# A change to a kernel

A Trainium2 kernel in raw Bass. Each change is traced through the code before it is run; then its result is given, and at the end why.

## The inputs

From the reference program:

~~~python
kernel_name = 'mk_adaln_d2_jaxref_r8_4ce3cd'
~~~

The reference program's inputs, by name, type and shape:

~~~text
L0_attn_x: float32 [1, 2048, 256]
L0_attn_slope_rate: float32 [16, 1, 1]
L0_attn_W_qkvu: float32 [1024, 256]
L0_attn_W_out: float32 [256, 256]
L0_ffn_w_gate_router: float32 [8, 256]
L0_ffn_w_gate_proj: float32 [8, 96, 256]
L0_ffn_w_up_proj: float32 [8, 96, 256]
L0_ffn_w_down_proj: float32 [8, 256, 96]
L0_c: float32 [1, 256]
L0_wmod: float32 [256, 1536]
L1_attn_W_K: float32 [16, 128, 256]
L1_attn_W_Q: float32 [16, 128, 256]
L1_attn_W_V: float32 [16, 128, 256]
L1_attn_W_O: float32 [256, 2048]
L1_ffn_gate_w: float32 [8, 256]
L1_ffn_base_gate_up: float32 [256, 1408]
L1_ffn_base_down: float32 [704, 256]
L1_ffn_expert_gate_up: float32 [8, 256, 1408]
L1_ffn_expert_down: float32 [8, 704, 256]
L1_c: float32 [1, 256]
L1_wmod: float32 [256, 1536]
~~~

## The kernel

This version passes the check below. Parts that the changes do not touch are left out, as marked.

~~~python
from contextlib import ExitStack
import concourse.bass as bass
from concourse import mybir
F32 = mybir.dt.float32
F32R = mybir.dt.float32r
I32 = mybir.dt.int32
ALU = mybir.AluOpType
ACT = mybir.ActivationFunctionType
AX = mybir.AxisListType
P = 128
LN_EPS = 1e-5
RMS_EPS = 1e-6
LEAST_GATE = 0.25
MASKED = -1e10
LOWEST = -3.0e38
class Turn:
    def __init__(self):
        self.fixed, self.round = 0, None
    def at(self):
        return self.fixed if self.round is None else self.fixed + self.round
    def next(self):
        at = self.at()
        self.fixed += 1
        return at
    def enter(self, i, per):
        self.round, self.start, self.per = i * per, self.fixed, per
    def leave(self, rounds):
        assert self.fixed == self.start + self.per, (self.fixed, self.start, self.per)
        self.fixed, self.round = self.start + self.per * rounds, None
def wait(eng, sem, value):
    if isinstance(value, int) and value <= 0:
        return
    eng.wait_ge(sem, value)
def two_blocks(nc, x_in, slope, w_qk, w_kvu, w_out0, router0, gu0, down0, c0, wmod0,
               w_k, w_q, w_v, w_o, router1, gu1, down1, c1, wmod1, out, stop=9):
    S, D = x_in.shape
    NT = S // P
    KB = D // P
    CH = 512
    NC_ = S // CH
    TC = CH // P
    H0 = slope.shape[0]
    D0 = D // H0
    STRIP = 32
    HG = P // STRIP
    G0 = H0 // HG
    H1, _, DH = w_k.shape
    E = router0.shape[1]
    ctx = ExitStack()
    with ctx:
        def sem(name):
            return ctx.enter_context(nc.semaphore(name))
        def sb(name, shape, dt=F32, where=ctx):
            return where.enter_context(nc.sbuf_tensor(name, shape, dt))
        bank = [ctx.enter_context(nc.psum_tensor(f"bank{n}", [P, 512], F32)) for n in range(8)]
        WORK, SIDE = 4, 4
# ... lines 57 to 72 left out
        def norm_buffers(where, tag):
            return (sb(f"xhat{tag}", [P, 2 * TC, D], where=where), sb(f"hf{tag}", [P, 4, CH], where=where))
# ... lines 75 to 125 left out
        F_L = [down0.shape[1], down1.shape[1]]
        FT = -(-F_L[1] // P)
        FMAX = F_L[1]
# ... lines 129 to 134 left out
        HID = 8
# ... lines 136 to 158 left out
        SLOT = 4
        def row_width(q, r):
            return (q * TC + r + 1) * P
        def row_start(q, r):
            return sum(row_width(NC_ - 2 + q % 2, a) + SLOT for a in range(r))
        prob = [sb(f"prob{n}", [P, row_start(n, TC)], where=st) for n in range(2)]
        PTR = 4
# ... lines 166 to 179 left out
        nmax = sb("nmax", [P, NC_, TC], where=st)
# ... lines 181 to 198 left out
        n_lo = [sem(f"n_lo{n}") for n in range(4)]
# ... lines 200 to 231 left out
        s_full = sem("s_full")
        s_free = sem("s_free")
        s_hi = sem("s_hi")
        s_row = sem("s_row")
        s_exp = sem("s_exp")
# ... lines 237 to 239 left out
        s_z = sem("s_z")
# ... lines 241 to 245 left out
        def mo(n):
            return ((xhat, hf), (xhat_m, hf_m), (xhat_s, hf_s), (xhat_m, hf_m))[n]
        XD = [1 + NT * a for a in (1, gu0.shape[0], H1, gu1.shape[0])]
        A_EXPS = H0 + G0 + 2
        A_BASE = 2 * 2 + NC_ * KB
        A_WORK = 2 * G0 + 6 * TC
        S_RING = 3
        HEAD_WORK = 2 * NC_ + TC * sum(range(1, NC_ + 1)) + NT // 2
        PAIR_WORK = NT // 2 + 2 * HEAD_WORK
        PAIR_SPLIT, PAIR_LOADS = 10, 7 * 16
        HEAD_PT = sum(TC * (q + 1) for q in range(NC_))
        Z_BANK = 7
        ORDER = [("K", 0, 0), ("Q", 0, 0), ("Q", 0, 1), ("V", 0, 0), ("S", 0, 0), ("Q", 0, 2), ("S", 0, 1),
                 ("Q", 0, 3), ("T", 0, 0), ("S", 0, 2), ("O", 0, 0), ("T", 0, 1), ("S", 0, 3), ("O", 0, 1),
                 ("T", 0, 2), ("K", 1, 0), ("Q", 1, 0), ("Q", 1, 1), ("O", 0, 2), ("T", 0, 3),
                 ("S", 1, 0), ("Q", 1, 2), ("O", 0, 3), ("S", 1, 1), ("Q", 1, 3),
                 ("T", 1, 0), ("S", 1, 2), ("O", 1, 0), ("T", 1, 1), ("S", 1, 3), ("O", 1, 1),
                 ("T", 1, 2), ("O", 1, 2), ("T", 1, 3), ("O", 1, 3)]
        ROWS_BY = {}
        for what, j, q in ORDER:
            if what == "S":
                ROWS_BY[j, q] = TC * (len(ROWS_BY) + 1)
        def work_of(what, q):
            return {"K": NC_, "Q": 1, "V": NT // 2, "S": TC * (q + 1), "T": 0, "O": TC // 2}[what]
        def work_behind(n):
            return sum(work_of(what, q) for what, _, q in ORDER[:n])
        assert work_behind(len(ORDER)) == PAIR_WORK and PAIR_WORK % S_RING == 0 and 2 * HEAD_PT % 4 == 0
        m_tiles = [[(f * P, min(P, F - f * P)) for f in range(-(-F // P))] for F in F_L]
        m_count = [gu0.shape[0], gu1.shape[0]]
        m_base = [A_BASE + NC_ * A_WORK + NC_ * KB]
        m_base.append(m_base[0] + m_count[0] * 2 * len(m_tiles[0]) * NC_ + 2 * NC_ * KB)
        @block.sync
        def _(sp):
            sp.dma_start(cin[:, :], c0).then_inc(c_loaded, 16)
            sp.dma_start(wmod[:, :, :], wmod0.rearrange("(k p) n -> p k n", p=P)).then_inc(wmod_loaded, 16)
            for c in range(NC_):
                sp.dma_start(x[:, c * TC:(c + 1) * TC, :],
                             x_in[c * CH:(c + 1) * CH, :].rearrange("(t p) d -> p t d", p=P)).then_inc(x_loaded[c], 16)
            sp.dma_start(nslope[:, :], slope.rearrange("h a b -> (a b) h").to_broadcast([P, H0])).then_inc(a_loaded[3], 16)
            with nc.allow_non_contiguous_dma(reason="one slope for each strip"):
                for r in range(HG):
                    sp.dma_start(nslope_s[r * STRIP:(r + 1) * STRIP, :],
                                 slope[r::HG].rearrange("h a b -> (a b) h").to_broadcast([STRIP, G0])).then_inc(a_loaded[4], 16)
            sp.dma_start(wqk[:, :, :], w_qk.rearrange("(k p) n -> p k n", p=P)).then_inc(a_loaded[0], 16)
            sp.dma_start(wkvu[:, :, :], w_kvu.rearrange("(k p) n -> p k n", p=P)).then_inc(a_loaded[1], 16)
            sp.dma_start(wo0[:, :, :], w_out0.rearrange("(k p) n -> p k n", p=P)).then_inc(a_loaded[2], 16)
            sp.wait_ge(mod_step, 5)
            sp.dma_start(cin[:, :], c1).then_inc(c_loaded, 16)
            sp.dma_start(wmod[:, :, :], wmod1.rearrange("(k p) n -> p k n", p=P)).then_inc(wmod_loaded, 16)
            def load_expert(n, e, before, before_dn):
                gu, dn, F = (gu0, gu1)[n], (down0, down1)[n], F_L[n]
                wait(sp, m_raw[n], before)
                sp.dma_start(mgu[:, :, 0:2 * F], gu[bass.ds(e, 1), :, :].rearrange("a (k p) f -> p (a k) f", p=P)).then_inc(m_gu[n], 16)
                wait(sp, m_raw[n], before_dn)
                full = F // P
                if full:
                    sp.dma_start(mdn[:, 0:full, :], dn[bass.ds(e, 1), 0:full * P, :].rearrange("a (f p) d -> p (a f) d", p=P)).then_inc(m_dn[n], 16)
                sp.dma_start(mdn[0:F - full * P, full, :], dn[bass.ds(e, 1), full * P:F, :].rearrange("a p d -> (a p) d")).then_inc(m_dn[n], 16)
            def mixture(n):
                router = (router0, router1)[n]
                sp.wait_ge(x_done[2 * n], XD[2 * n])
                sp.dma_start(rt[:, :, :], router.rearrange("(k p) e -> p k e", p=P)).then_inc(m_rt[n], 16)
                sp.wait_ge(n_lo[2 * n + 1], NC_ * KB)
                load_expert(n, 0, 0, 0)
                rounds = (m_count[n] - 1) // 2
                with sp.Fori(0, rounds) as i:
                    for half in range(2):
                        load_expert(n, 2 * i + half + 1, i * 10 + 5 * half + 2, i * 10 + 5 * half + 5)
                if m_count[n] - 2 * rounds == 2:
                    load_expert(n, m_count[n] - 1, 10 * rounds + 2, 10 * rounds + 5)
            if stop >= 1:
                mixture(0)
            if stop >= 2:
                sp.wait_ge(x_done[1], XD[1])
                def load_pair(i):
                    for j in range(2):
                        for a, w in enumerate((w_k, w_q)):
                            sp.dma_start(wkq[:, :, (2 * j + a) * DH:(2 * j + a + 1) * DH],
                                         w[bass.ds(2 * i + j, 1), :, :].rearrange("a (k p) h -> p (a k) h", p=P)).then_inc(s_w, 16)
                        sp.dma_start(wv[:, :, j * DH:(j + 1) * DH],
                                     w_v[bass.ds(2 * i + j, 1), :, :].rearrange("a (k p) h -> p (a k) h", p=P)).then_inc(s_w, 16)
                    sp.dma_start(wo[:, :, :], w_o[bass.ds(2 * i, 2), :, :].rearrange("a p d -> p a d")).then_inc(s_w, 16)
                load_pair(0)
                with sp.Fori(0, H1 // 2 - 1) as i:
                    sp.wait_ge(s_split, i * PAIR_SPLIT + PAIR_SPLIT)
                    load_pair(i + 1)
            if stop >= 3:
                mixture(1)
            last = min(stop, 3)
            sp.wait_ge(x_done[last], XD[last])
            for c in range(NC_):
                sp.dma_start(out[c * CH:(c + 1) * CH, :].rearrange("(t p) d -> p t d", p=P),
                             x[:, c * TC:(c + 1) * TC, :]).then_inc(stored, 16)
            sp.wait_ge(stored, 16 * NC_)
        @block.gpsimd
        def _(pool):
            def rounded(out_, in_):
                ones_ = one[:, :].rearrange("p (a b) -> p a b", a=1).to_broadcast(list(in_.shape))
                return pool.tensor_tensor(out_, in_, ones_, ALU.mult)
# ... lines 345 to 391 left out
            with pool.Fori(0, NC_) as i:
                pool.wait_ge(n_lo[0], KB * i + KB)
                pool.wait_ge(work_full, A_BASE + i * A_WORK)
                for k in range(KB):
# ... lines 396 to 414 left out
            def mixture(n):
# ... lines 416 to 430 left out
                T = m_count[n]
# ... lines 432 to 444 left out
            if stop >= 2:
                pool.wait_ge(x_done[1], XD[1])
                pool.memset(negmask[:, :], 0.0).then_inc(s_neg, 1)
                pool.wait_ge(s_neg, 1)
                pool.affine_select(out=negmask[:, :], in_=negmask[:, :], compare_op=ALU.is_ge, fill=MASKED,
                                   base=0, pattern=[[-1, P]], channel_multiplier=1).then_inc(s_neg, 1)
                after = {(what, j, q): work_behind(n + 1) for n, (what, j, q) in enumerate(ORDER)}
                def split_pair(pair, used):
                    at = pair * PAIR_SPLIT
                    pool.wait_ge(s_w, pair * PAIR_LOADS + PAIR_LOADS)
                    def split(hi, lo, raw, step):
                        rounded(hi, raw).then_inc(s_split, 1)
                        pool.wait_ge(s_split, at + step + 1)
                        pool.tensor_tensor(lo, raw, hi.bitcast(F32), ALU.subtract).then_inc(s_split, 1)
                    used(after["V", 0, 0])
                    split(wv_hi[:, :, :], wv_lo[:, :, :], wv[:, :, :], 0)
                    for j in range(2):
                        used(after["Q", j, NC_ - 1])
                        c = slice(2 * j * DH, (2 * j + 2) * DH)
                        split(wkq_hi[:, :, c], wkq_lo[:, :, c], wkq[:, :, c], 2 + 2 * j)
                    for j in range(2):
                        pool.tensor_tensor(wo[:, j, :], wo[:, j, :], gates[1][:, 0, :], ALU.mult).then_inc(s_split, 1)
                    pool.wait_ge(s_split, at + 8)
                    used(PAIR_WORK)
                    split(wo_hi[:, :, :], wo_lo[:, :, :], wo[:, :, :], 8)
                split_pair(0, lambda work: None)
                with pool.Fori(0, H1 // 2 - 1) as i:
                    split_pair(i + 1, lambda work: pool.wait_ge(s_full, i * PAIR_WORK + work))
            if stop >= 3:
                mixture(1)
        @block.vector
        def _(dve):
            work = Turn()
            for n in range(2):
# ... lines 479 to 494 left out
                dve.tensor_scalar(gsgn[:, :, :], g, 0.0, 2.0, ALU.is_ge, ALU.mult).then_inc(mod_step, 1)
                dve.scalar_tensor_tensor(gabs[:, :, :], g, -1.0, g, ALU.mult, ALU.max).then_inc(mod_step, 1)
                dve.wait_ge(mod_step, 5 * n + 3)
                dve.tensor_scalar(gabs[:, :, :], gabs[:, :, :], LEAST_GATE, None, ALU.max).then_inc(mod_step, 1)
                dve.wait_ge(mod_step, 5 * n + 4)
                dve.scalar_tensor_tensor(g, gsgn[:, :, :], -1.0, gabs[:, :, :], ALU.add, ALU.mult).then_inc(mod_step, 1)
            def norm(n):
                xh, hfb = mo(n)
                layer, v = n // 2, 2 * (n % 2)
                if n:
                    dve.wait_ge(x_done[n - 1], XD[n - 1])
                for t in range(NT):
                    if n == 0 and t % TC == 0:
                        dve.wait_ge(x_loaded[t // TC], 16)
                    dve.bn_stats(stats[:, t, :], x[:, t, :]).then_inc(n_step[n], 1)
                dve.wait_ge(n_step[n], NT)
                dve.tensor_tensor(msum[:, :], stats[:, :, 1], stats[:, :, 4], ALU.add).then_inc(n_step[n], 1)
                dve.tensor_tensor(mdif[:, :], stats[:, :, 1], stats[:, :, 4], ALU.subtract).then_inc(n_step[n], 1)
                dve.tensor_tensor(vsum[:, :], stats[:, :, 2], stats[:, :, 5], ALU.add).then_inc(n_step[n], 1)
                dve.wait_ge(n_step[n], NT + 3)
                dve.tensor_tensor(mdif[:, :], mdif[:, :], mdif[:, :], ALU.mult).then_inc(n_step[n], 1)
                dve.tensor_scalar(msum[:, :], msum[:, :], 0.5, None, ALU.mult).then_inc(n_step[n], 1)
                dve.wait_ge(n_step[n], NT + 4)
                dve.scalar_tensor_tensor(vsum[:, :], mdif[:, :], D / 4, vsum[:, :], ALU.mult, ALU.add).then_inc(n_step[n], 1)
                dve.wait_ge(n_std[n], 1)
                dve.reciprocal(rstd[:, :], rstd[:, :]).then_inc(n_step[n], 1)
                dve.wait_ge(n_step[n], NT + 7)
                first = work.at()
                lo_of = lambda u: (h_lo[:, u % KB, u // KB * CH:(u // KB + 1) * CH], h_hi[:, u % KB, u // KB * CH:(u // KB + 1) * CH])
                def lo_part(u):
                    lo, hi = lo_of(u)
                    dve.wait_ge(n_hi[n], u + 1)
                    dve.tensor_tensor(lo, hfb[:, u % 4, :], hi.bitcast(F32), ALU.subtract).then_inc(n_lo[n], 1)
                def turned(c):
                    for k in range(KB):
                        u, at = c * KB + k, work.next()
                        dve.wait_ge(work_full, at + 1)
                        dve.tensor_scalar(hfb[:, u % 4, :], bank[at % WORK][:, :], cols[layer][:, v + 1, k:k + 1],
                                          cols[layer][:, v, k:k + 1], ALU.mult, ALU.add).then_inc(work_free, 1)
                        if u >= 1:
                            lo_part(u - 1)
                for c in range(NC_):
                    if c >= 2:
                        dve.wait_ge(work_full, first + KB * (c - 1))
                    for t in range(c * TC, (c + 1) * TC):
                        dve.tensor_scalar(xh[:, t % (2 * TC), :], x[:, t, :], msum[:, t:t + 1], rstd[:, t:t + 1],
                                          ALU.subtract, ALU.mult).then_inc(n_xhat[n], 1)
                    if c >= 1:
                        turned(c - 1)
                turned(NC_ - 1)
                lo_part(NC_ * KB - 1)
            def tables():
                dve.wait_ge(consts, 8)
                dve.tensor_copy(lag[:, :], lag_i[:, :]).then_inc(a_tab, 1)
                dve.tensor_copy(rowf[:, :], rowi[:, :]).then_inc(a_tab, 1)
                dve.tensor_copy(endf[:, :], endi[:, :]).then_inc(a_tab, 1)
                dve.wait_ge(a_loaded[3], 16)
                dve.tensor_scalar(nslope[:, :], nslope[:, :], -1.0, None, ALU.mult).then_inc(a_tab, 1)
                dve.wait_ge(a_loaded[4], 16 * HG)
                dve.tensor_scalar(nslope_s[:, :], nslope_s[:, :], -1.0, None, ALU.mult).then_inc(a_tab, 1)
                dve.wait_ge(a_tab, 5)
                dve.tensor_scalar(lag[:, :], lag[:, :], 0.0, None, ALU.max).then_inc(a_tab, 1)
            def linear_attention():
                dve.wait_ge(a_exp, A_EXPS)
# ... lines 559 to 569 left out
                    def by_token(t):
                        at = work.next()
                        dve.wait_ge(a_ks, token(t) + 1)
                        dve.tensor_tensor(kd[:, t % 2, :, 0:D0], ksil[:, t % 2, :].rearrange("p (h d) -> p h d", d=D0),
                                          kdec[:, :].rearrange("p (h a) -> p h a", a=1).to_broadcast([P, H0, D0]), ALU.mult).then_inc(a_kd, 1)
                        dve.tensor_copy(vt[:, t % 2, :], bank[(work.fixed - 1) % WORK][:, D:2 * D]).then_inc(work_free, 1)
                        work.next()
                        dve.wait_ge(work_full, at + 2)
                        dve.tensor_copy(ut[:, t % 2, :], bank[(work.fixed - 1) % WORK][:, 0:D]).then_inc(work_free, 1)
                    def out_lo(t):
                        at = work.next()
                        dve.wait_ge(a_ohi, token(t) + 1)
                        dve.tensor_tensor(oT_lo[:, t, :], bank[(work.fixed - 1) % WORK][:, 0:D], oT_hi[:, t, :].bitcast(F32),
                                          ALU.subtract).then_inc(work_free, 1)
# ... lines 584 to 621 left out
            def mixture(n):
# ... lines 623 to 625 left out
                def done(ins):
                    step[0] += 1
                    ins.then_inc(m_top[n], 1)
                    dve.wait_ge(m_top[n], step[0])
                done(dve.tensor_copy(rt_hi[:, :, :], rt[:, :, :]))
                done(dve.tensor_tensor(rt_lo[:, :, :], rt[:, :, :], rt_hi[:, :, :].bitcast(F32), ALU.subtract))
# ... lines 632 to 656 left out
                        def lo_part():
                            u = lo.next()
                            w = tiles[f_of[0]][1]
                            f_of[0] += 1
                            dve.wait_ge(m_hi[n], u + 1)
                            s = (lo.fixed - 1) % HID
                            dve.tensor_tensor(hid_lo[0:w, s, :], hid[0:w, (lo.fixed - 1) % 2, :], hid_hi[0:w, s, :].bitcast(F32),
                                              ALU.subtract).then_inc(m_lo[n], 1)
# ... lines 665 to 701 left out
            def softmax_attention():
# ... lines 703 to 706 left out
                exps = Turn()
                dve.memset(rinv[:, :, :], 0.0).then_inc(s_free, S_RING)
                dve.memset(spare[:, :], 0.0).then_inc(x_done[2], 1)
                dve.wait_ge(s_neg, 2)
                def projected(lo, hi, scale=None):
                    u, b = work_s.next(), bank[(work_s.fixed - 1) % S_RING]
                    dve.wait_ge(s_hi, his.next() + 1)
                    src = b[:, :]
                    if len(lo.shape) == 3:
                        src = src.rearrange("p (t h) -> p t h", t=2)
                    if scale is None:
                        dve.tensor_tensor(lo, src, hi.bitcast(F32), ALU.subtract).then_inc(s_free, 1)
                    else:
                        dve.scalar_tensor_tensor(lo, src, scale, hi.bitcast(F32), ALU.mult, ALU.subtract).then_inc(s_free, 1)
                def keys(j, q):
                    for c in range(NC_):
                        projected(KT_lo[:, c * CH:(c + 1) * CH], KT_hi[:, c * CH:(c + 1) * CH])
                def queries(j, q):
                    projected(QT_lo[:, q % 2, :], QT_hi[:, q % 2, :], DH ** -0.5)
                def values(j, q):
                    for t in range(0, NT, 2):
                        projected(V_lo[:, t:t + 2, :], V_hi[:, t:t + 2, :])
                def scores(j, q):
                    p = prob[q % 2]
                    for r in range(TC):
                        at0, width = row_start(q, r), row_width(q, r)
                        for c in range(q + 1):
                            u, b = work_s.next(), bank[(work_s.fixed - 1) % S_RING]
                            dve.wait_ge(s_full, u + 1)
                            n = CH if c < q else r * P
                            if n:
                                ins = dve.tensor_scalar(p[:, at0 + c * CH:at0 + c * CH + n], b[:, 0:n], 1.0, LOWEST, ALU.mult, ALU.max,
                                                        accum_out=p[:, at0 + width + c:at0 + width + c + 1])
                            if c < q:
                                ins.then_inc(s_free, 1)
                            else:
                                dve.tensor_tensor(p[:, at0 + width - P:at0 + width], b[:, n:n + P], negmask[:, :], ALU.add).then_inc(s_free, 1)
                        dve.wait_ge(s_free, u + 1 + S_RING)
                        rows.next()
                        dve.tensor_reduce(nmax[:, q, r:r + 1], p[:, at0 + width - P:at0 + width + q + (r > 0)], AX.X, ALU.max,
                                          negate=True).then_inc(s_row, 1)
                def turned(j, q):
                    for kt in range(TC * (q + 1)):
                        r0 = max(0, kt - TC * q) * P
                        u = pt.next()
                        s = (pt.fixed - 1) % 4
                        dve.wait_ge(s_phi, u + 1)
                        dve.tensor_tensor(pT_lo[:, s, r0:CH], bank[S_RING + s][:, r0:CH], pT_hi[:, s, r0:CH].bitcast(F32),
                                          ALU.subtract).then_inc(s_plo, 1)
                    dve.wait_ge(s_zhi, z.next() + 1)
                    dve.tensor_tensor(zT_lo[:, :], bank[Z_BANK][:, :], zT_hi[:, :].bitcast(F32), ALU.subtract).then_inc(s_zlo, 1)
                def outputs(j, q):
                    e = exps.next()
                    dve.wait_ge(s_exp, ROWS_BY[j, q] + rounds_rows())
                    dve.reciprocal(rinv[:, q, :], rsum[:, q, :]).then_inc(s_inv, 1)
                    dve.wait_ge(s_inv, e + 1)
                    dve.wait_ge(x_done[2], added.at() + 1)
                    for t in range(TC):
                        if t % 2 == 0:
                            u = work_s.next()
                            dve.wait_ge(s_full, u + 1)
                            b = bank[(work_s.fixed - 1) % S_RING]
                        k = q * TC + t
                        ins = dve.scalar_tensor_tensor(x[:, k, :], b[:, t % 2 * D:(t % 2 + 1) * D], rinv[:, q, t:t + 1], x[:, k, :],
                                                       ALU.mult, ALU.add)
                        added.next()
                        ins.then_inc(x_done[2], 1)
                        if t % 2:
                            dve.wait_ge(x_done[2], added.at() + 1)
                            dve.memset(spare[:, :], 0.0).then_inc(s_free, 1)
                steps = {"K": keys, "Q": queries, "V": values, "S": scores, "T": turned, "O": outputs}
                with dve.Fori(0, H1 // 2) as i:
                    rounds_rows = lambda: i * (2 * NT)
                    work_s.enter(i, PAIR_WORK)
                    for turn, per in ((pt, 2 * HEAD_PT), (added, 2 * NT), (rows, 2 * NT), (z, 2 * NC_),
                                      (his, NT // 2 + 4 * NC_), (exps, 2 * NC_)):
                        turn.enter(i, per)
                    for what, j, q in ORDER:
                        steps[what](j, q)
                for turn in (work_s, pt, added, rows, z, his, exps):
                    turn.leave(H1 // 2)
            tables()
# ... lines 789 to 800 left out
        def _(act):
# ... lines 802 to 808 left out
            def norm(n):
                _, hfb = mo(n)
                act.wait_ge(n_step[n], NT + 6)
                act.activation(rstd[:, :], vsum[:, :], ACT.Sqrt, scale=1.0 / D, bias=eps_ln[:, :]).then_inc(n_std[n], 1)
                for u in range(NC_ * KB):
                    at = work.next()
                    act.wait_ge(work_free, at + 1)
                    act.activation(h_hi[:, u % KB, u // KB * CH:(u // KB + 1) * CH], hfb[:, u % 4, :], ACT.Copy).then_inc(n_hi[n], 1)
            def tables():
                act.wait_ge(a_tab, 6)
                for g in range(G0):
                    for r in range(HG):
                        h = g * HG + r
                        act.activation(decay[:, r, g, :], lag[:, :], ACT.Exp, scale=nslope[:, h:h + 1]).then_inc(a_exp, 1)
                for g in range(G0):
                    act.activation(qdec[:, g, :], rowf[:, :], ACT.Exp, scale=nslope_s[:, g:g + 1]).then_inc(a_exp, 1)
                act.activation(kdec[:, :], nslope[:, :], ACT.Exp, scale=endf[:, :]).then_inc(a_exp, 1)
                act.activation(bdec[:, :], nslope_s[:, :], ACT.Exp, scale=float(P)).then_inc(a_exp, 1)
# ... lines 827 to 835 left out
                    def by_token(t):
                        at = work.next()
                        act.wait_ge(work_full, at + 1)
                        act.activation(ksil[:, t % 2, :], bank[(work.fixed - 1) % WORK][:, 0:D], ACT.Silu).then_inc(a_ks, 1)
                        work.next()
                    def out_hi(t):
                        at = work.next()
                        act.wait_ge(work_full, at + 1)
                        act.activation(oT_hi[:, t, :], bank[(work.fixed - 1) % WORK][:, 0:D], ACT.Copy).then_inc(a_ohi, 1)
# ... lines 845 to 868 left out
                        def hi_part(f, at):
                            w = tiles[f][1]
                            hi.next()
                            act.wait_ge(work_free, at + 2)
                            act.activation(hid_hi[0:w, (hi.fixed - 1) % HID, :], hid[0:w, (hi.fixed - 1) % 2, :],
                                           ACT.Copy).then_inc(m_hi[n], 1)
# ... lines 875 to 897 left out
            def softmax_attention():
                work_s, pt, z, rows = Turn(), Turn(), Turn(), Turn()
                def projected(hi, scale=1.0):
                    u, b = work_s.next(), bank[(work_s.fixed - 1) % S_RING]
                    src = b[:, :]
                    if len(hi.shape) == 3:
                        src = src.rearrange("p (t h) -> p t h", t=2)
                    act.wait_ge(s_full, u + 1)
                    act.activation(hi, src, ACT.Copy, scale=scale).then_inc(s_hi, 1)
                def keys(j, q):
                    for c in range(NC_):
                        projected(KT_hi[:, c * CH:(c + 1) * CH])
                def queries(j, q):
                    projected(QT_hi[:, q % 2, :], DH ** -0.5)
                def values(j, q):
                    for t in range(0, NT, 2):
                        projected(V_hi[:, t:t + 2, :])
                def scores(j, q):
                    for r in range(TC):
                        at0, width = row_start(q, r), row_width(q, r)
                        work_s.fixed += q + 1
                        act.wait_ge(s_row, rows.next() + 1)
                        act.activation(prob[q % 2][:, at0:at0 + width], prob[q % 2][:, at0:at0 + width], ACT.Exp,
                                       bias=nmax[:, q, r:r + 1], accum_out=rsum[:, q, r:r + 1]).then_inc(s_exp, 1)
                def turned(j, q):
                    for kt in range(TC * (q + 1)):
                        r0 = max(0, kt - TC * q) * P
                        u = pt.next()
                        s = (pt.fixed - 1) % 4
                        act.wait_ge(s_pt, u + 1)
                        act.activation(pT_hi[:, s, r0:CH], bank[S_RING + s][:, r0:CH], ACT.Copy).then_inc(s_phi, 1)
                    act.wait_ge(s_z, z.next() + 1)
                    act.activation(zT_hi[:, :], bank[Z_BANK][:, :], ACT.Copy).then_inc(s_zhi, 1)
                def outputs(j, q):
                    work_s.fixed += TC // 2
                steps = {"K": keys, "Q": queries, "V": values, "S": scores, "T": turned, "O": outputs}
                with act.Fori(0, H1 // 2) as i:
                    for turn, per in ((work_s, PAIR_WORK), (pt, 2 * HEAD_PT), (z, 2 * NC_), (rows, 2 * NT)):
                        turn.enter(i, per)
                    for what, j, q in ORDER:
                        steps[what](j, q)
                for turn in (work_s, pt, z, rows):
                    turn.leave(H1 // 2)
            tables()
# ... lines 942 to 953 left out
        def _(pe):
            work = Turn()
            def work_bank():
                at = work.next()
                wait(pe, work_free, at + 1 - WORK)
                return bank[(work.fixed - 1) % WORK]
            def three(dst, lhs, rhs, first, last):
                for a, b in ((0, 0), (0, 1), (1, 0)):
                    ins = pe.matmul(dst, lhs[a], rhs[b], start=first and (a, b) == (0, 0),
                                    stop=last and (a, b) == (1, 0), skip_group_check=True)
                return ins
# ... lines 965 to 982 left out
            def norm(n):
                xh, _ = mo(n)
                for c in range(NC_):
                    pe.wait_ge(n_xhat[n], (c + 1) * TC)
                    for k in range(KB):
                        b = work_bank()
                        for t in range(TC):
                            ins = pe.transpose(b[:, t * P:(t + 1) * P], xh[:, (c * TC + t) % (2 * TC), k * P:(k + 1) * P], ident[:, :])
                        ins.then_inc(work_full, 1)
# ... lines 992 to 1007 left out
                    def by_token(t):
                        for c0_, c1_ in ((0, 2 * D), (2 * D, 3 * D)):
                            b = work_bank()
                            for k in range(KB):
                                ins = three(b[:, 0:c1_ - c0_], [h[:, k, t * P:(t + 1) * P] for h in hc],
                                            [w[:, k, c0_:c1_] for w in (wkvu_hi, wkvu_lo)], k == 0, k == KB - 1)
                            ins.then_inc(work_full, 1)
                        return work.at()
                    def turn_out(t, gated):
                        b = work_bank()
                        pe.wait_ge(work_free, gated + 1)
                        for k in range(KB):
                            ins = pe.transpose(b[:, k * P:(k + 1) * P], ou[:, t % 2, k * P:(k + 1) * P], ident[:, :])
                        ins.then_inc(work_full, 1)
                        return work.at()
# ... lines 1023 to 1067 left out
            def mixture(n):
# ... lines 1069 to 1071 left out
                pe.wait_ge(m_top[n], 2)
                pe.wait_ge(n_lo[2 * n + 1], NC_ * KB)
                for t in range(NT):
                    for k in range(KB):
# ... lines 1076 to 1119 left out
            def softmax_attention():
                work_s, pt, z, rows = Turn(), Turn(), Turn(), Turn()
                h = (h_hi, h_lo)
                pe.wait_ge(n_lo[2], NC_ * KB)
                key_at, query_at, value_at, rows_at, z_at = {}, {}, {}, {}, {}
                def ring():
                    at = work_s.next()
                    pe.wait_ge(s_free, at + 1)
                    return bank[(work_s.fixed - 1) % S_RING]
                def read(at):
                    pe.wait_ge(s_free, at + 1 + S_RING)
                def keys(j, q):
                    pe.wait_ge(s_split, rounds_of(PAIR_SPLIT) + 4 + 2 * j)
                    for c in range(NC_):
                        b = ring()
                        for k in range(KB):
                            ins = three(b[:, :], [w[:, k, 2 * j * DH:(2 * j + 1) * DH] for w in (wkq_hi, wkq_lo)],
                                        [a[:, k, c * CH:(c + 1) * CH] for a in h], k == 0, k == KB - 1)
                        ins.then_inc(s_full, 1)
                def queries(j, q):
                    b = ring()
                    query_at[j, q] = work_s.at() - 1
                    for k in range(KB):
                        ins = three(b[:, :], [w[:, k, (2 * j + 1) * DH:(2 * j + 2) * DH] for w in (wkq_hi, wkq_lo)],
                                    [a[:, k, q * CH:(q + 1) * CH] for a in h], k == 0, k == KB - 1)
                    ins.then_inc(s_full, 1)
                def values(j, q):
                    pe.wait_ge(s_split, rounds_of(PAIR_SPLIT) + 2)
                    for t in range(NT):
                        if t % 2 == 0:
                            b = ring()
                        for k in range(KB):
                            ins = three(b[:, t % 2 * 2 * DH:(t % 2 + 1) * 2 * DH], [a[:, k, t * P:(t + 1) * P] for a in h],
                                        [w[:, k, :] for w in (wv_hi, wv_lo)], t % 2 == 0 and k == 0, k == KB - 1)
                        if t % 2:
                            ins.then_inc(s_full, 1)
                    value_at[0] = work_s.at() - 1
                def scores(j, q):
                    read(query_at[j, q])
                    for r in range(TC):
                        for c in range(q + 1):
                            b = ring()
                            n = CH if c < q else (r + 1) * P
                            three(b[:, 0:n], [a[:, q % 2, r * P:(r + 1) * P] for a in (QT_hi, QT_lo)],
                                  [a[:, c * CH:c * CH + n] for a in (KT_hi, KT_lo)], True, True).then_inc(s_full, 1)
                        rows.next()
                        rows_at[j, q, r] = rows.at()
                def turn(j, q, kt, s):
                    p = prob[q % 2]
                    for r in range(max(0, kt - TC * q), TC):
                        if kt == 0:
                            pe.wait_ge(s_exp, rows_at[j, q, r])
                        at0 = row_start(q, r) + kt * P
                        ins = pe.transpose(bank[S_RING + s][:, r * P:(r + 1) * P], p[:, at0:at0 + P], ident[:, :])
                    ins.then_inc(s_pt, 1)
                def turned(j, q):
                    count, ahead = TC * (q + 1), 3
                    first = pt.fixed
                    for kt in range(min(ahead, count)):
                        turn(j, q, kt, (first + kt) % 4)
                    if q == 0:
                        read(value_at[0])
                    for kt in range(count):
                        s, r0 = (first + kt) % 4, max(0, kt - TC * q) * P
                        pe.wait_ge(s_plo, pt.next() + 1)
                        ins = three(bank[Z_BANK][:, r0:CH], [a[:, kt, j * DH:(j + 1) * DH] for a in (V_hi, V_lo)],
                                    [a[:, s, r0:CH] for a in (pT_hi, pT_lo)], kt == 0, kt == count - 1)
                        if kt + ahead < count:
                            turn(j, q, kt + ahead, (first + kt + ahead) % 4)
                    ins.then_inc(s_z, 1)
                    z.next()
                    z_at[j, q] = z.at()
                def outputs(j, q):
                    if j == 0 and q == 0:
                        pe.wait_ge(s_split, rounds_of(PAIR_SPLIT) + PAIR_SPLIT)
                    for t in range(TC):
                        if t % 2 == 0:
                            b = ring()
                        if t == 0:
                            pe.wait_ge(s_zlo, z_at[j, q])
                        ins = three(b[:, t % 2 * D:(t % 2 + 1) * D], [a[:, t * P:(t + 1) * P] for a in (zT_hi, zT_lo)],
                                    [w[:, j, :] for w in (wo_hi, wo_lo)], t % 2 == 0, True)
                        if t % 2:
                            ins.then_inc(s_full, 1)
                steps = {"K": keys, "Q": queries, "V": values, "S": scores, "T": turned, "O": outputs}
                with pe.Fori(0, H1 // 2) as i:
                    rounds_of = lambda per: i * per
                    for turn_, per in ((work_s, PAIR_WORK), (pt, 2 * HEAD_PT), (z, 2 * NC_), (rows, 2 * NT)):
                        turn_.enter(i, per)
                    for what, j, q in ORDER:
                        steps[what](j, q)
                for turn_ in (work_s, pt, z, rows):
                    turn_.leave(H1 // 2)
            norm(0)
# ... lines 1214 to 1225 left out
    def a(name):
        return np.asarray(inputs[name])
# ... lines 1228 to 1251 left out
def kernel(**inputs):
# ... lines 1253 to 1257 left out
    for name, a in arrays_of(inputs).items():
        arrays[f"in_{name}_dram"] = a
        args.append(nc.dram_tensor(f"in_{name}_dram", a.shape, mybir.dt.from_np(a.dtype), kind="ExternalInput").ap())
    shape = arrays["in_x_dram"].shape
    args.append(nc.dram_tensor("out_0_dram", shape, F32, kind="ExternalOutput").ap())
# ... lines 1263 to 1266 left out
~~~

## The check

Each version is built for the chip and then run in the instruction-level simulator with its race detector on. The run must end, and the outputs must be finite and agree with the reference within bounds. A version can fail by a data race, a semaphore race, a deadlock, NaN or inf, wrong values, a read of memory that it has not written, or a refusal by the build. The simulator fills memory that was never written with NaN and refuses most reads of bytes that still belong to an earlier tile.

## Change 1, to the kernel above

~~~diff
--- before.py
+++ after.py
@@ -255,21 +255,38 @@
         PAIR_SPLIT, PAIR_LOADS = 10, 7 * 16
         HEAD_PT = sum(TC * (q + 1) for q in range(NC_))
         Z_BANK = 7
-        ORDER = [("K", 0, 0), ("Q", 0, 0), ("Q", 0, 1), ("V", 0, 0), ("S", 0, 0), ("Q", 0, 2), ("S", 0, 1),
-                 ("Q", 0, 3), ("T", 0, 0), ("S", 0, 2), ("O", 0, 0), ("T", 0, 1), ("S", 0, 3), ("O", 0, 1),
-                 ("T", 0, 2), ("K", 1, 0), ("Q", 1, 0), ("Q", 1, 1), ("O", 0, 2), ("T", 0, 3),
-                 ("S", 1, 0), ("Q", 1, 2), ("O", 0, 3), ("S", 1, 1), ("Q", 1, 3),
-                 ("T", 1, 0), ("S", 1, 2), ("O", 1, 0), ("T", 1, 1), ("S", 1, 3), ("O", 1, 1),
-                 ("T", 1, 2), ("O", 1, 2), ("T", 1, 3), ("O", 1, 3)]
+        ORDER = [[("K", 0, 0)], [("Q", 0, 0)], [("Q", 0, 1)],
+                 [("V", 0, 0), ("S", 0, 0)], [("Q", 0, 2)], [("S", 0, 1)], [("Q", 0, 3)],
+                 [("T", 0, 0), ("S", 0, 2)], [("O", 0, 0)],
+                 [("T", 0, 1), ("S", 0, 3)], [("K", 1, 0)], [("O", 0, 1)], [("Q", 1, 0)], [("Q", 1, 1)],
+                 [("T", 0, 2), ("S", 1, 0)], [("Q", 1, 2)], [("O", 0, 2)],
+                 [("T", 0, 3), ("S", 1, 1)], [("Q", 1, 3)], [("O", 0, 3)],
+                 [("T", 1, 0), ("S", 1, 2)], [("O", 1, 0)],
+                 [("T", 1, 1), ("S", 1, 3)], [("O", 1, 1)],
+                 [("T", 1, 2)], [("O", 1, 2)], [("T", 1, 3)], [("O", 1, 3)]]
+        IN_ORDER = [step for line in ORDER for step in line]
+        AHEAD = 3
+        def parts_of(what, q):
+            return {"T": TC * (q + 1), "S": TC * (q + 1), "V": NT // 2}.get(what, 1)
+        def take(steps, line):
+            runs = [(steps[what](j, q), parts_of(what, q)) for what, j, q in line]
+            most = max(n for _, n in runs)
+            for p in range(most):
+                for run, n in runs:
+                    for _ in range((p + 1) * n // most - p * n // most):
+                        next(run)
+            for run, _ in runs:
+                for _ in run:
+                    pass
         ROWS_BY = {}
-        for what, j, q in ORDER:
+        for what, j, q in IN_ORDER:
             if what == "S":
                 ROWS_BY[j, q] = TC * (len(ROWS_BY) + 1)
         def work_of(what, q):
             return {"K": NC_, "Q": 1, "V": NT // 2, "S": TC * (q + 1), "T": 0, "O": TC // 2}[what]
         def work_behind(n):
-            return sum(work_of(what, q) for what, _, q in ORDER[:n])
-        assert work_behind(len(ORDER)) == PAIR_WORK and PAIR_WORK % S_RING == 0 and 2 * HEAD_PT % 4 == 0
+            return sum(work_of(what, q) for what, _, q in IN_ORDER[:n])
+        assert work_behind(len(IN_ORDER)) == PAIR_WORK and PAIR_WORK % S_RING == 0 and 2 * HEAD_PT % 4 == 0
         m_tiles = [[(f * P, min(P, F - f * P)) for f in range(-(-F // P))] for F in F_L]
         m_count = [gu0.shape[0], gu1.shape[0]]
         m_base = [A_BASE + NC_ * A_WORK + NC_ * KB]
@@ -305,7 +322,6 @@
                 router = (router0, router1)[n]
                 sp.wait_ge(x_done[2 * n], XD[2 * n])
                 sp.dma_start(rt[:, :, :], router.rearrange("(k p) e -> p k e", p=P)).then_inc(m_rt[n], 16)
-                sp.wait_ge(n_lo[2 * n + 1], NC_ * KB)
                 load_expert(n, 0, 0, 0)
                 rounds = (m_count[n] - 1) // 2
                 with sp.Fori(0, rounds) as i:
@@ -448,7 +464,7 @@
                 pool.wait_ge(s_neg, 1)
                 pool.affine_select(out=negmask[:, :], in_=negmask[:, :], compare_op=ALU.is_ge, fill=MASKED,
                                    base=0, pattern=[[-1, P]], channel_multiplier=1).then_inc(s_neg, 1)
-                after = {(what, j, q): work_behind(n + 1) for n, (what, j, q) in enumerate(ORDER)}
+                after = {(what, j, q): work_behind(n + 1) for n, (what, j, q) in enumerate(IN_ORDER)}
                 def split_pair(pair, used):
                     at = pair * PAIR_SPLIT
                     pool.wait_ge(s_w, pair * PAIR_LOADS + PAIR_LOADS)
@@ -456,7 +472,7 @@
                         rounded(hi, raw).then_inc(s_split, 1)
                         pool.wait_ge(s_split, at + step + 1)
                         pool.tensor_tensor(lo, raw, hi.bitcast(F32), ALU.subtract).then_inc(s_split, 1)
-                    used(after["V", 0, 0])
+                    used(after["S", 0, 0])
                     split(wv_hi[:, :, :], wv_lo[:, :, :], wv[:, :, :], 0)
                     for j in range(2):
                         used(after["Q", j, NC_ - 1])
@@ -721,11 +737,14 @@
                 def keys(j, q):
                     for c in range(NC_):
                         projected(KT_lo[:, c * CH:(c + 1) * CH], KT_hi[:, c * CH:(c + 1) * CH])
+                    yield
                 def queries(j, q):
                     projected(QT_lo[:, q % 2, :], QT_hi[:, q % 2, :], DH ** -0.5)
+                    yield
                 def values(j, q):
                     for t in range(0, NT, 2):
                         projected(V_lo[:, t:t + 2, :], V_hi[:, t:t + 2, :])
+                        yield
                 def scores(j, q):
                     p = prob[q % 2]
                     for r in range(TC):
@@ -741,18 +760,23 @@
                                 ins.then_inc(s_free, 1)
                             else:
                                 dve.tensor_tensor(p[:, at0 + width - P:at0 + width], b[:, n:n + P], negmask[:, :], ALU.add).then_inc(s_free, 1)
-                        dve.wait_ge(s_free, u + 1 + S_RING)
-                        rows.next()
-                        dve.tensor_reduce(nmax[:, q, r:r + 1], p[:, at0 + width - P:at0 + width + q + (r > 0)], AX.X, ALU.max,
-                                          negate=True).then_inc(s_row, 1)
+                                dve.wait_ge(s_free, u + 1 + S_RING)
+                                rows.next()
+                                dve.tensor_reduce(nmax[:, q, r:r + 1], p[:, at0 + width - P:at0 + width + q + (r > 0)], AX.X,
+                                                  ALU.max, negate=True).then_inc(s_row, 1)
+                            yield
                 def turned(j, q):
                     for kt in range(TC * (q + 1)):
+                        if kt >= AHEAD:
+                            yield
                         r0 = max(0, kt - TC * q) * P
                         u = pt.next()
                         s = (pt.fixed - 1) % 4
                         dve.wait_ge(s_phi, u + 1)
                         dve.tensor_tensor(pT_lo[:, s, r0:CH], bank[S_RING + s][:, r0:CH], pT_hi[:, s, r0:CH].bitcast(F32),
                                           ALU.subtract).then_inc(s_plo, 1)
+                    for _ in range(AHEAD):
+                        yield
                     dve.wait_ge(s_zhi, z.next() + 1)
                     dve.tensor_tensor(zT_lo[:, :], bank[Z_BANK][:, :], zT_hi[:, :].bitcast(F32), ALU.subtract).then_inc(s_zlo, 1)
                 def outputs(j, q):
@@ -774,6 +798,7 @@
                         if t % 2:
                             dve.wait_ge(x_done[2], added.at() + 1)
                             dve.memset(spare[:, :], 0.0).then_inc(s_free, 1)
+                    yield
                 steps = {"K": keys, "Q": queries, "V": values, "S": scores, "T": turned, "O": outputs}
                 with dve.Fori(0, H1 // 2) as i:
                     rounds_rows = lambda: i * (2 * NT)
@@ -781,8 +806,8 @@
                     for turn, per in ((pt, 2 * HEAD_PT), (added, 2 * NT), (rows, 2 * NT), (z, 2 * NC_),
                                       (his, NT // 2 + 4 * NC_), (exps, 2 * NC_)):
                         turn.enter(i, per)
-                    for what, j, q in ORDER:
-                        steps[what](j, q)
+                    for line in ORDER:
+                        take(steps, line)
                 for turn in (work_s, pt, added, rows, z, his, exps):
                     turn.leave(H1 // 2)
             tables()
@@ -907,35 +932,47 @@
                 def keys(j, q):
                     for c in range(NC_):
                         projected(KT_hi[:, c * CH:(c + 1) * CH])
+                    yield
                 def queries(j, q):
                     projected(QT_hi[:, q % 2, :], DH ** -0.5)
+                    yield
                 def values(j, q):
                     for t in range(0, NT, 2):
                         projected(V_hi[:, t:t + 2, :])
+                        yield
                 def scores(j, q):
                     for r in range(TC):
                         at0, width = row_start(q, r), row_width(q, r)
-                        work_s.fixed += q + 1
+                        for c in range(q):
+                            work_s.fixed += 1
+                            yield
+                        work_s.fixed += 1
                         act.wait_ge(s_row, rows.next() + 1)
                         act.activation(prob[q % 2][:, at0:at0 + width], prob[q % 2][:, at0:at0 + width], ACT.Exp,
                                        bias=nmax[:, q, r:r + 1], accum_out=rsum[:, q, r:r + 1]).then_inc(s_exp, 1)
+                        yield
                 def turned(j, q):
                     for kt in range(TC * (q + 1)):
+                        if kt >= AHEAD:
+                            yield
                         r0 = max(0, kt - TC * q) * P
                         u = pt.next()
                         s = (pt.fixed - 1) % 4
                         act.wait_ge(s_pt, u + 1)
                         act.activation(pT_hi[:, s, r0:CH], bank[S_RING + s][:, r0:CH], ACT.Copy).then_inc(s_phi, 1)
+                    for _ in range(AHEAD):
+                        yield
                     act.wait_ge(s_z, z.next() + 1)
                     act.activation(zT_hi[:, :], bank[Z_BANK][:, :], ACT.Copy).then_inc(s_zhi, 1)
                 def outputs(j, q):
                     work_s.fixed += TC // 2
+                    yield
                 steps = {"K": keys, "Q": queries, "V": values, "S": scores, "T": turned, "O": outputs}
                 with act.Fori(0, H1 // 2) as i:
                     for turn, per in ((work_s, PAIR_WORK), (pt, 2 * HEAD_PT), (z, 2 * NC_), (rows, 2 * NT)):
                         turn.enter(i, per)
-                    for what, j, q in ORDER:
-                        steps[what](j, q)
+                    for line in ORDER:
+                        take(steps, line)
                 for turn in (work_s, pt, z, rows):
                     turn.leave(H1 // 2)
             tables()
@@ -1136,6 +1173,7 @@
                             ins = three(b[:, :], [w[:, k, 2 * j * DH:(2 * j + 1) * DH] for w in (wkq_hi, wkq_lo)],
                                         [a[:, k, c * CH:(c + 1) * CH] for a in h], k == 0, k == KB - 1)
                         ins.then_inc(s_full, 1)
+                    yield
                 def queries(j, q):
                     b = ring()
                     query_at[j, q] = work_s.at() - 1
@@ -1143,6 +1181,7 @@
                         ins = three(b[:, :], [w[:, k, (2 * j + 1) * DH:(2 * j + 2) * DH] for w in (wkq_hi, wkq_lo)],
                                     [a[:, k, q * CH:(q + 1) * CH] for a in h], k == 0, k == KB - 1)
                     ins.then_inc(s_full, 1)
+                    yield
                 def values(j, q):
                     pe.wait_ge(s_split, rounds_of(PAIR_SPLIT) + 2)
                     for t in range(NT):
@@ -1153,7 +1192,8 @@
                                         [w[:, k, :] for w in (wv_hi, wv_lo)], t % 2 == 0 and k == 0, k == KB - 1)
                         if t % 2:
                             ins.then_inc(s_full, 1)
-                    value_at[0] = work_s.at() - 1
+                            value_at[0] = work_s.at() - 1
+                            yield
                 def scores(j, q):
                     read(query_at[j, q])
                     for r in range(TC):
@@ -1162,8 +1202,10 @@
                             n = CH if c < q else (r + 1) * P
                             three(b[:, 0:n], [a[:, q % 2, r * P:(r + 1) * P] for a in (QT_hi, QT_lo)],
                                   [a[:, c * CH:c * CH + n] for a in (KT_hi, KT_lo)], True, True).then_inc(s_full, 1)
-                        rows.next()
-                        rows_at[j, q, r] = rows.at()
+                            if c == q:
+                                rows.next()
+                                rows_at[j, q, r] = rows.at()
+                            yield
                 def turn(j, q, kt, s):
                     p = prob[q % 2]
                     for r in range(max(0, kt - TC * q), TC):
@@ -1173,7 +1215,7 @@
                         ins = pe.transpose(bank[S_RING + s][:, r * P:(r + 1) * P], p[:, at0:at0 + P], ident[:, :])
                     ins.then_inc(s_pt, 1)
                 def turned(j, q):
-                    count, ahead = TC * (q + 1), 3
+                    count, ahead = TC * (q + 1), AHEAD
                     first = pt.fixed
                     for kt in range(min(ahead, count)):
                         turn(j, q, kt, (first + kt) % 4)
@@ -1186,9 +1228,11 @@
                                     [a[:, s, r0:CH] for a in (pT_hi, pT_lo)], kt == 0, kt == count - 1)
                         if kt + ahead < count:
                             turn(j, q, kt + ahead, (first + kt + ahead) % 4)
-                    ins.then_inc(s_z, 1)
-                    z.next()
-                    z_at[j, q] = z.at()
+                        if kt == count - 1:
+                            ins.then_inc(s_z, 1)
+                            z.next()
+                            z_at[j, q] = z.at()
+                        yield
                 def outputs(j, q):
                     if j == 0 and q == 0:
                         pe.wait_ge(s_split, rounds_of(PAIR_SPLIT) + PAIR_SPLIT)
@@ -1201,13 +1245,14 @@
                                     [w[:, j, :] for w in (wo_hi, wo_lo)], t % 2 == 0, True)
                         if t % 2:
                             ins.then_inc(s_full, 1)
+                    yield
                 steps = {"K": keys, "Q": queries, "V": values, "S": scores, "T": turned, "O": outputs}
                 with pe.Fori(0, H1 // 2) as i:
                     rounds_of = lambda per: i * per
                     for turn_, per in ((work_s, PAIR_WORK), (pt, 2 * HEAD_PT), (z, 2 * NC_), (rows, 2 * NT)):
                         turn_.enter(i, per)
-                    for what, j, q in ORDER:
-                        steps[what](j, q)
+                    for line in ORDER:
+                        take(steps, line)
                 for turn_ in (work_s, pt, z, rows):
                     turn_.leave(H1 // 2)
             norm(0)
~~~

### Trace

1. Hunks, in order.
- ORDER becomes lines of steps; `take` interleaves generators; V/S00, T/S pairs; K1, Q10, Q11 move earlier; AHEAD=3. ROWS_BY and work_behind use IN_ORDER.
- SP `mixture`: `sp.wait_ge(n_lo[2 * n + 1], NC_ * KB)` removed before `load_expert(n, 0, 0, 0)`; touches mgu, mdn, m_gu, m_dn.
- Pool: `after` from IN_ORDER; the wv split waits for `after["S", 0, 0]`.
- DVE, ACT, PE: yields added; reduce on nmax, rows, value_at, s_z moved inside loops; loops call `take`.

2. Sizes. ORDER uses q=0..3, so NC_=4, TC=4, NT=16. HEAD_WORK = 8+40+8 = 56, PAIR_WORK = 120, HEAD_PT = 40. IN_ORDER holds 3+2+3+2+1+2+4+2+2+2+2+2+1+2+1+4 = 35 steps, the same set as the old 35, so the assert and every `leave` total hold.

3. Do yields match `parts_of`? PE turned yields count times; DVE and ACT yield (count−3)+3 = count times; scores yield TC(q+1); values 8. No `next` meets an exhausted generator, and the trailing DVE/ACT zT copies run in the drain loop. T takes no ring slot, so only V/S00 interleaves slots: most=8, S advances on odd p. K00 holds slots 0-3, Q00 4, Q01 5, then V 6, V 7, S 8, V 9, V 10, S 11, V 12, V 13, S 14, V 15, V 16, S 17 on all three engines. Slot numbering agrees.

4. `value_at[0]` ends at 16; `read(16)` waits s_free ≥ 20, given by DVE's V_lo subtraction of slot 16 (start value 3, one increment per slot). Pool: after["V",0,0] = 14 would be too early now; after["S",0,0] = 18 ≥ 17, the count after the last V matmul. Closed by the changed `used` line.

5. Deadlock in line T00/S02? most=12; T advances at p=2,5,8,11. PE: S0, S1, then three transposes (wait s_exp for rows of S00, done earlier), `wait_ge(s_plo, 1)`. ACT at p=2 first copies pT kt0..2, which wait only on s_pt, then waits on s_row. DVE: S0, S1, then lo kt0..2, then S2 with its reduce. S2's matmul follows z kt0 on PE, which needs only plo kt0, queued on DVE ahead of S2. Part 2 copies kt3, whose transpose PE issued in part 1. In general, part m on ACT/DVE needs PE part m−1, and PE part m needs DVE part ≤ m: no cycle. In T02/S10 (12 against 4) and T03/S11 (16 against 8) T comes first in each p, with the same dependence.

6. prob reuse. Does S02 write prob[0] while T00 still transposes it? Both use `row_start` with widths for q=2: 1152+4, so row0 starts 0, row1 1156, row2 2440, row3 3852. T00 transposes kt0 (rows 0-3), kt1, kt2 at p=2, kt3 (row 3 only) at p=2 after z kt0. S02 row0 chunk c=0 is written by DVE at p=0 into prob[0][:, 0:512], after only `s_full` for that slot. T00's transpose kt0, r=0 reads `p[:, at0:at0+P]` = columns 0:128 at p=2 of PE, after S0 and S1 matmuls.

7. Following step 6. In the old order T00 came wholly before S02, so S02's s_full implied the transposes were done (matmuls complete in program order, per the Trainium skill, TensorE page). Now `(p+1)*4//12 − p*4//12` is 0 for p=0 and p=1. PE issues S02 r0 c0 and c1, increments s_full, and DVE writes columns 0:512 and 512:1024 of prob[0]. PE then issues `pe.transpose(..., p[:, 0:128])` with only `pe.wait_ge(s_exp, rows_at[j, q, r])`, met long before. Nothing orders the DVE write of columns 0:128 with the PE read of the same columns: PE's ring wait for S02's second slot, s_free ≥ at+1, covers the slot three back (Q03's predecessor, S01), not slot c0. The DVE write waits on PE's matmul, not on the later transpose. This is a true data race on prob[0], and on the likely schedule the softmax row 0 of q=0 is replaced by raw scores.

8. Is the DVE write ordered after ACT's exp of S00 row 0 in prob[0]? DVE `projected` for Q02 waits s_hi, incremented by an ACT instruction issued after that exp; so the conflict left is the PE read. In T01/S03 (8 against 16) T advances first at p=1: S03 r0 c0 is written at p=0 into prob[1][:, 0:512], and T01's kt0 transpose of row 0 reads 0:128 at p=1. The same race. In T02/S10, S10 r0 comes at p=2 and writes 0:128 after kt0 is transposed in PE order; r1 at p=5 writes 1156:1413, its accumulator column 1412 included (kt0, kt1 and the first column of kt2 of row 1, done). That pair is ordered. T10/S12 and T11/S13 repeat the fault.

9. Removed SP wait. `load_expert(n, 0, 0, 0)` now follows only `x_done[2n] ≥ XD`; `wait(sp, m_raw, 0)` emits nothing. The DMA into mgu and mdn can therefore overlap norm(2n+1), which uses xhat_m, hf_m, h_hi, h_lo. Whether mgu/mdn share bytes with buffers still live is decided by allocation lines that are left out. Under their own names, earlier users finish before x_done: for n=0 no earlier writer, for n=1 mixture(0) ended before x_done[1]. From the printed lines no conflict follows; if an alias existed it would also be a data race, met earlier, in mixture(0).

10. Remaining places. QT slot reuse: Q02 overwrites QT slot 0 after s_hi/s_full of slot 18, behind S00's matmuls on PE; Q12 follows line T02/S10 likewise. K10 overwrites KT after S03 in PE order, slot-gated by s_full. nmax[q] and rsum[q]: S10 writes rsum[:,0] after O00's reciprocal, through s_row on DVE; S11 follows O01; S12 follows O02; S13 follows O03. O02 waits ROWS_BY[0,2]=12, unchanged since S order is unchanged. zT: T's final copy waits s_z, issued on PE after the previous O's matmuls. No new operands or buffers appear, so the build has nothing new to refuse.

11. Weighing. The build passes and no wait cycle was found. The first certain fault is in pair 0, line T00/S02: DVE's `tensor_scalar` into prob[0][:, 0:512] and PE's transpose of prob[0][:, 0:128] have no semaphore between them on any schedule. The possible alias of step 9 would give the same class. Wrong values would follow only at the end; the race detector should stop the run first. The forecast is a data race.

Verdict before the run: it fails with a data race (chance of passing: 3 in 100).

### Result

The version failed with a data race.

~~~text
RaceCondition: Single-core race (core 0)
WRITE(prob0) without proper synchronization with prior op READ(prob0) which is PE instruction #2339, but this WRITE is only synchronized with PE instructions through #2335.
Prior Instruction I-6828 :  PE Matmult wait:S[s_exp]>=R[PE_tmp_6825] out=[dt.float32@bank3_set:[[512, 128], [1, 128]]] in=[dt.float32@ident_set:[[128, 128], [1, 128]], dt.float32@prob0_set:[[5392, 128], [1, 128]]] start_tensor_calc=True stop_tensor_calc=True is_transpose=True tile_size=(128, 128) tile_position=(0, 0) 
Current Instruction I-1794 : DVE TensorScalarPtr wait:S[s_full]>=R[DVE_tmp_1791] out=[dt.float32@prob0_set:[[5392, 128], [1, 512]], dt.float32@prob0_set+1152:[[5392, 128], [1, 1]]] in=[dt.float32@bank1_set:[[512, 128], [1, 512]], 1, -300000000000000000000000000000000000000] op0=AluOpType.mult reverse0=False op1=AluOpType.max reverse1=False apply_transpose=False is_tensor_scalar_addr=False is_scalar_tensor_tensor=False is_tensor_tensor_scan=False negate_second_output=False  update:S[s_free]++1
~~~

## Trying a fix

Step 7 found it: bank3 is T00's kt 0, `prob0_set+1152` is S02's row 0. T01/S03 repeats it; T03/S11 also writes column 640 before kt 5. A repair must pair each T with an S on the other `prob`; merely advancing T's first part leaves the latter faults.

~~~diff
--- before.py
+++ after.py
@@ -257,12 +257,13 @@
         Z_BANK = 7
         ORDER = [[("K", 0, 0)], [("Q", 0, 0)], [("Q", 0, 1)],
-                 [("V", 0, 0), ("S", 0, 0)], [("Q", 0, 2)], [("S", 0, 1)], [("Q", 0, 3)],
-                 [("T", 0, 0), ("S", 0, 2)], [("O", 0, 0)],
-                 [("T", 0, 1), ("S", 0, 3)], [("K", 1, 0)], [("O", 0, 1)], [("Q", 1, 0)], [("Q", 1, 1)],
-                 [("T", 0, 2), ("S", 1, 0)], [("Q", 1, 2)], [("O", 0, 2)],
-                 [("T", 0, 3), ("S", 1, 1)], [("Q", 1, 3)], [("O", 0, 3)],
-                 [("T", 1, 0), ("S", 1, 2)], [("O", 1, 0)],
-                 [("T", 1, 1), ("S", 1, 3)], [("O", 1, 1)],
-                 [("T", 1, 2)], [("O", 1, 2)], [("T", 1, 3)], [("O", 1, 3)]]
+                 [("V", 0, 0), ("S", 0, 0)], [("Q", 0, 2)],
+                 [("T", 0, 0), ("S", 0, 1)], [("Q", 0, 3)], [("O", 0, 0)],
+                 [("T", 0, 1), ("S", 0, 2)], [("O", 0, 1)],
+                 [("T", 0, 2), ("S", 0, 3)], [("K", 1, 0)], [("O", 0, 2)], [("Q", 1, 0)], [("Q", 1, 1)],
+                 [("T", 0, 3), ("S", 1, 0)], [("Q", 1, 2)], [("O", 0, 3)],
+                 [("T", 1, 0), ("S", 1, 1)], [("Q", 1, 3)], [("O", 1, 0)],
+                 [("T", 1, 1), ("S", 1, 2)], [("O", 1, 1)],
+                 [("T", 1, 2), ("S", 1, 3)], [("O", 1, 2)],
+                 [("T", 1, 3)], [("O", 1, 3)]]
         IN_ORDER = [step for line in ORDER for step in line]
         AHEAD = 3
~~~

Each T now shares its line with an S on the other `prob`, and a buffer is rewritten only in a line after all its transposes. The 35 steps, 120 slots, S order and `after["S", 0, 0]` of 18 remain. Every Q follows the last reader of its QT slot, K10 follows S03, and each O precedes the next T; no cycle appears. The removed SP wait may still hide an overlap in `mixture(1)`, since its allocations are left out. Chance of passing: 87 in 100.

The patched version passed the check.

The run confirms that the re-paired `ORDER` cures the race and leaves no other that the check finds; it was not run on a chip. What goes is the S two places on beside a T, which is S(j,q+2) beside T(j,q) and also T(0,2)/S(1,0) and T(0,3)/S(1,1); each T but the last now has the next S beside it, and K(1,0) moves later. "Each T now shares its line with an S" is false: T(1,3) stands alone. "must pair each T" is too strong: step 8 showed T02/S10 ordered. The forecast's risk in `mixture(1)` rested on left-out allocations.

## Why change 1 failed

The rule comes from the Trainium skill, "Trainium Architecture — The Big Picture": engines are ordered only through semaphores. Before the change, T(0,0) came wholly before S(0,2) on PE. The Trainium skill's TensorE page says matmuls complete in program order, so `s_full` implied that the transposes were done.

A chip would be harmed too: when DVE writes first, raw scores are transposed in place of probabilities (not run).

The trace in hindsight. The verdict before the run was right, by the right cause, and step 7 decided it. Its "likely schedule", with DVE writing first, is not the one reported: the message names PE's read as the prior operation.

Step 5 is false in "three transposes": three `turn` calls issue 4+3+2 = 9.

Step 8 left out T(0,3)/S(1,1), which the try supplied. The write of column 640 comes at p=1, the transpose of 640:768 at p=2 (not run alone).

Step 9 rested on left-out allocation and mixture lines. The patched version also lacks that SP wait, and the simulator reports no race there.

To carry over. When two steps that ran one after the other are interleaved, check whether they touch the same bytes, as two steps that index the same slot of a double buffer do (here `prob[q % 2]`). Then check that the wait before each write covers the last read of those columns by another engine, as a wait for an increment on that read itself does, or for one on a later instruction of the reading engine that completes after it. Accumulator columns count as written.
